# A change to a kernel

A Trainium2 kernel in raw Bass. Each change is traced through the code before it is run; then its result is given, and at the end why.

## The inputs

From the reference program:

~~~python
kernel_name = 'mk_seq_preln_d1_jaxref_r8_daf3a8'
~~~

The reference program's inputs, by name, type and shape:

~~~text
L0_attn_x: float32 [1, 2048, 256]
L0_attn_global_tokens: float32 [1, 16, 256]
L0_attn_ln_scale: float32 [256]
L0_attn_ln_bias: float32 [256]
L0_attn_Wq: float32 [256, 256]
L0_attn_Wk: float32 [256, 256]
L0_attn_Wv: float32 [256, 256]
L0_attn_Wo: float32 [256, 256]
L0_ffn_gate_w: float32 [64, 256]
L0_ffn_w_gate: float32 [64, 176, 256]
L0_ffn_w_up: float32 [64, 176, 256]
L0_ffn_w_down: float32 [64, 256, 176]
L0_ffn_sh_gate: float32 [352, 256]
L0_ffn_sh_up: float32 [352, 256]
L0_ffn_sh_down: float32 [256, 352]
~~~

## The kernel

This version passes the check below. Parts that the changes do not touch are left out, as marked.

~~~python
from contextlib import ExitStack
from itertools import groupby
import concourse.bass as bass
from concourse import mybir
F32 = mybir.dt.float32
BF16 = mybir.dt.bfloat16
I32 = mybir.dt.int32
U32 = mybir.dt.uint32
ALU = mybir.AluOpType
ACT = mybir.ActivationFunctionType
AX = mybir.AxisListType
P = 128
T, D = 2048, 256
NT = T // P
DC = D // P
H, HD, G, WIN = 16, 16, 16, 32
BLK = 64
NB = P // BLK
WK = WIN + BLK
NK = WK + G
RG = 4
NJ = H // RG
HV = HD + 1
EX, TOPK, F, FS = 64, 6, 176, 352
CAP = 2 * ((T * TOPK + EX - 1) // EX)
MAIN = 256
TPE = CAP // P
FT = F - P
W1C = 2 * P + 64 + FT
META = D
ROW = 272
ZW = 2176
ZN = EX * P * ROW // (P * ZW)
LN_EPS = 1e-5
SM_SCALE = float(HD) ** -0.5
NEG = -1e30
BIG = 1 << 15
UN = 4
YS = 6
LAST_C = 53
FC = 3
NL = 2
NTL = 4
NPAIR = (NT - NL - NTL) // 2
NTP = NTL // 2
NQ = NT // 4
WARM = (10, 3, 2)
PIECES = ((0, 1), (1, 3), (4, 4), (8, 4), (12, 4))
NORMED = (0, 1, NQ, 2 * NQ)
BY_DVE = range(2, 6)
FSP = FC * P
AHEAD = 12
FIXED = UN
LEVELS = ((1, 128), (2, 124), (2, 120), (1, 116), (1, 112), (8, 108), (8, 104), (7, 100), (8, 96), (7, 92),
          (2, 88), (7, 84), (3, 80), (2, 76), (1, 72))
BY_RANK = [P] * FIXED + [h for n, h in LEVELS for _ in range(n)]
RUNS = ((0, 20), (44, EX), (20, 44))
RANKS = [r for first, end in RUNS for r in range(first, end)]
HALF = [BY_RANK[r] for r in RANKS]
KEY = 1 << 18
WSLOT = 2 * W1C + 2 * D
class Step:
    def __init__(self, off, i=None, coef=0):
        self.off, self.i, self.coef = off, i, coef
    def __add__(self, n):
        return Step(self.off + n, self.i, self.coef)
    def __sub__(self, n):
        return self + -n
    def times(self, per, n=0):
        const = per * self.off + n
        return const if self.i is None else self.i * (per * self.coef) + const
    def turn(self, per, n=0, ring=UN):
        const = per * (self.off // ring) + n
        return const if self.i is None else self.i * (per * self.coef // ring) + const
    @property
    def slot(self):
        return self.off % UN
    @property
    def odd(self):
        return self.off % 2
    def first(self, n=1):
        return self.i is None and self.off < n
def build(nc, x, glob, ln_s, ln_b, wq, wk, wv, wo, gate, w1, w2, shg, shu, shd, out):
    rows = nc.dram_tensor("expert_rows", (EX * CAP, ROW), F32, kind="Internal").ap()
    acc_b = nc.dram_tensor("acc_b", (T, D), F32, kind="Internal").ap()
    acc_c = nc.dram_tensor("acc_c", (T, D), F32, kind="Internal").ap()
    with ExitStack() as ctx:
        def sb(name, shape, dt=F32):
            return ctx.enter_context(nc.sbuf_tensor(name, shape, dt))
        def sem(name):
            return ctx.enter_context(nc.semaphore(name))
        def sem2(name, n=2):
            return [sem(f"{name}{j}") for j in range(n)]
        PS = ctx.enter_context(nc.psum_tensor("PS", [P, 8, 512], F32))
        passed = sem("passed")
        def hold(e, sm, value):
            e.wait_ge(sm, value)
            if not isinstance(value, int):
                e.sem_inc(passed, 1)
# ... lines 100 to 113 left out
        XN = sb("XN", [P, 2, D])
# ... lines 115 to 130 left out
        QT = sb("QT", [P, 2, DC, NB, 2, BLK])
        KW = sb("KW", [P, 2, DC, NB, NK])
        VS = sb("VS", [P, UN, H, HV])
        VW = sb("VW", [P, UN, NB, H, HV])
        SMX = sb("SMX", [P, NT * D])
        SM = SMX[:, 0:2 * H * NK].rearrange("p (t h k) -> p t h k", t=2, h=H)
        XA = SMX[:, :].rearrange("p (t d) -> p t d", t=NT)
        smax = sb("smax", [P, 2, H])
        PT = sb("PT", [P, RG, NJ, P])
        rden = sb("rden", [P, H])
        AO = sb("AO", [P, 2, D])
        AOT = sb("AOT", [P, 2, DC, P])
        X1 = sb("X1", [P, NT, D])
        XR = sb("XR", [P, UN, ROW])
# ... lines 145 to 157 left out
        M = sb("M", [P, 2, EX], BF16)
# ... lines 159 to 164 left out
        tie = sb("tie", [EX, EX])
        room = sb("room", [1, EX])
        rank_at = sb("rank_at", [EX, EX])
        count_e = sb("count_e", [EX, 1])
# ... lines 169 to 180 left out
        TH = sb("TH", [P, FC, P])
        SG1 = sb("SG1", [P, FC, P])
        SH = sb("SH", [P, FC, P])
# ... lines 184 to 188 left out
        XG = sb("XG", [P, UN, 2, ROW])
        XET = sb("XET", [P, 2, DC, MAIN])
# ... lines 191 to 194 left out
        SL = sb("SL", [P, 2, 2, MAIN])
        HE = PT[:, :, :, :].rearrange("p g j q -> p (g j q)").rearrange("p (u t n) -> p u t n", u=UN, t=2)
        YE = sb("YE", [P, YS, 2, D])
        zero = sb("zero", [P, ZW])
        XB = sb("XB", [P, NT, D])
# ... lines 200 to 202 left out
        def w1_home(j):
            if j < UN:
                return W1[:, j]
            flat, k = lent[j - UN]
            return flat[:, k * WSLOT:k * WSLOT + 2 * W1C].rearrange("p (c n) -> p c n", c=DC)
        def w2_home(j):
            if j < UN:
                return W2[:, j]
            flat, k = lent[j - UN]
            return flat[:, k * WSLOT + 2 * W1C:(k + 1) * WSLOT].rearrange("p (t d) -> p t d", t=2)
# ... lines 213 to 261 left out
        silu_ready, h_ready = sem("silu_ready"), sem("h_ready")
        dn_done, y_ready = sem("dn_done"), sem("y_ready")
        y_stored = sem2("y_stored", YS)
        b_closed, out_closed = sem("b_closed"), sem("out_closed")
        c_back, b_back, out_back = sem("c_back"), sem2("b_back", 4), sem2("out_back", 4)
# ... lines 267 to 288 left out
        LB, LP, LC, LD, LE, LF = 1, 2, 3, 4, 5, 6
        def steps(step):
            for j in range(max(LP + NT + NPAIR + 1, NT + LF)):
                step(j)
        def normed(b):
            return sum(first <= b for first in NORMED)
        def live(b):
            return 0 <= b < NT
        def early(b):
            return 0 <= b < NL
        def pair_halves():
            yield 0, slice(0, 2)
            yield 1, slice(2, FC)
        def pair_ps(first, h):
            n = (2 - h) * 2 * P
            return PS[:, first + h, 0:n].rearrange("p (f t) -> p f t", t=2 * P)
        def pair_home(p):
            return (SG2, 6) if p in (NPAIR - 1, NPAIR + 1) else (SH2, 7)
        def vw_all(b):
            return 48 * (b // UN + 1) - (16 if b % UN == 0 else 0)
# ... lines 309 to 320 left out
        def rest_in_flight(engine, step):
            with engine.Fori(0, EX // AHEAD) as i:
                for j in range(AHEAD):
                    step(Step(EX + j, i, AHEAD))
            for p in range(EX + EX // AHEAD * AHEAD, 2 * EX):
                step(Step(p))
        def has(e, end):
            return e.i is not None or 0 <= e.off < end
        def even_half(e):
            return P
        def graded_half(e):
            return HALF[e.off]
        def moved(half):
            return (half + 15) // 16 * 16
        def home(e):
            return e.off % AHEAD
        def target(e):
            return e.off % 3 if e.i is not None or e.off <= LAST_C else e.off % 2
        def same_target(e):
            if e.i is None and e.off > LAST_C:
                n = 1
                while target(e - n) != target(e):
                    n += 1
                return e - n
            return e - 3
        def y_home(e):
            return e.off % YS
        def y_uses(j, end=EX):
            return (end - 1 - j) // YS + 1
        def adds_before(e, nt):
            return e.turn(32, 0, YS) if nt == 2 else e.turn(16, 16 * y_uses(y_home(e)), YS)
        def sums_before(e, nt):
            return e.times(2) if nt == 2 else e.times(1, EX)
        def tokens(v, b, n):
            return v[b * P:(b + n) * P, :].rearrange("(t p) d -> p t d", p=P)
        TAIL = (4, 7)
        NE = 3
        ctx.enter_context(nc.allow_low_precision(reason="whole numbers up to 16"))
        block = ctx.enter_context(nc.Block())
        def zero_piece(engine, t, k):
            dst = rows.rearrange("(e t p) r -> t e (p r)", t=TPE, p=P)[t].rearrange("e (h w) -> e h w", h=2)
            return engine.dma_start(dst[:, :, k * ZW:(k + 1) * ZW], zero[:, :])
        @block.sync
        def _(sp):
            def piece(q):
                t, n = PIECES[q]
                sp.dma_start(X1[:, t:t + n, :], x[t * P:(t + n) * P, :].rearrange("(t p) d -> p t d", p=P))\
                  .then_inc(x_loaded[q], 16)
            piece(0)
            sp.dma_start(lns[:, 0, :], ln_s).then_inc(ln_loaded, 16)
            sp.dma_start(lns[:, 1, :], ln_b).then_inc(ln_loaded, 16)
            for q in range(1, len(PIECES)):
                piece(q)
            chunk = "(c p) n -> p c n"
            for dst, src in ((wo_s, wo), (gate_s, gate)):
                sp.dma_start(dst[:, :, :], src.rearrange(chunk, p=P)).then_inc(wog_loaded, 16)
            sp.dma_start(shg_s[:, :, 0:FS], shg.rearrange(chunk, p=P)).then_inc(sh_loaded, 16)
            sp.dma_start(shu_s[:, :, 0:FS], shu.rearrange(chunk, p=P)).then_inc(sh_loaded, 16)
            sp.dma_start(shd_s[:, 0:2, :], shd[0:2 * P, :].rearrange(chunk, p=P)).then_inc(sh_loaded, 16)
            sp.dma_start(shd_s[0:FS - 2 * P, 2, :], shd[2 * P:FS, :]).then_inc(sh_loaded, 16)
            def weights(e, j):
                sp.dma_start(W1S[j], w1[bass.ds(e, 1)].rearrange("e p c n -> p (e c) n")).then_inc(ew_loaded[j], 16)
                sp.dma_start(W2S[j][:, 0, :], w2[bass.ds(e, 1), 0:P].rearrange("e p n -> p (e n)")).then_inc(ew_loaded[j], 16)
                sp.dma_start(W2S[j][0:FT, 1, :], w2[bass.ds(e, 1), P:F].rearrange("e p n -> p (e n)"))\
                  .then_inc(ew_loaded[j], 16)
            slots = rows.rearrange("(e s) r -> e s r", e=EX)
            def expert_rows(e, j, first, nt, half=P):
                h = moved(half)
                sp.dma_start(XG[0:h, j, 0:nt, :],
                             slots[bass.ds(e, 1), first:first + nt * h, :].rearrange("e (p t) r -> p (e t) r", t=nt))\
                  .then_inc(xg_loaded[j], 16)
            def expert(p):
                return sp.value_load(ids[0:1, bass.ds(p, 1)], min_val=0, max_val=EX - 1)
            def step(s):
                a = s
                if live(a):
                    sp.wait_ge(v_evac, a + 1)
                    if a >= UN:
                        sp.wait_ge(pv_done, RG * (a - UN + 1))
                    v = a % UN
                    sp.dma_start(VW[WIN:WK, v, 0], VS[0:BLK, a % UN]).then_inc(vw_loaded[v], 16)
                    sp.dma_start(VW[0:WK, v, 1], VS[BLK - WIN:P, a % UN]).then_inc(vw_loaded[v], 16)
                    if a > 0:
                        sp.dma_start(VW[0:WIN, v, 0], VS[P - WIN:P, (a - 1) % UN]).then_inc(vw_loaded[v], 16)
                if s == LF + 2:
                    for j in range(UN):
                        weights(j, j)
                if s == 2 * LF:
                    for t in range(TPE):
                        sp.wait_ge(tile_zeroed[t], 16 * ZN)
                    sp.wait_ge(sums_ready, 16 * 3)
            steps(step)
            sp.wait_ge(pt_done, RG * NT)
            sp.wait_ge(pv_done, RG * NT)
            sp.wait_ge(order_ready, 1)
            sp.wait_ge(routed, 1)
            for j in range(UN):
                expert_rows(j, j, 0, 2)
            for j in range(FIXED, AHEAD - 2):
                weights(expert(j), j)
            full = sp.value_load(crowded[0:1, 0:1], min_val=0, max_val=T)
            with sp.If(full < 1):
                for p in range(EX - UN):
                    sp.wait_ge(et_done, p + 1)
                    sp.wait_ge(idx_ready, p + 1)
                    n = p + UN
                    expert_rows(expert(n), n % UN, 0, 2, HALF[n])
                    if p < 2:
                        weights(expert(AHEAD - 2 + p), AHEAD - 2 + p)
                    elif p - 2 + AHEAD < EX:
                        sp.wait_ge(dn_done, p - 1)
                        weights(expert(p - 2 + AHEAD), (p - 2) % AHEAD)
            with sp.Else():
                for p in range(2):
                    sp.wait_ge(et_done, p + 1)
                    sp.wait_ge(idx_ready, p + 1)
                    expert_rows(expert(p + UN), p % UN, 0, 2)
                    weights(expert(AHEAD - 2 + p), AHEAD - 2 + p)
                with sp.Fori(0, EX // AHEAD - 1) as i:
                    for j in range(AHEAD):
                        hold(sp, et_done, i * AHEAD + (j + 3))
                        hold(sp, idx_ready, i * AHEAD + (j + 3))
                        expert_rows(expert(i * AHEAD + (j + 2 + UN)), (j + 2) % UN, 0, 2)
                        hold(sp, dn_done, i * AHEAD + (j + 1))
                        weights(expert(i * AHEAD + (j + AHEAD)), j)
                for p in range(EX - EX % AHEAD - AHEAD + 2, EX - UN):
                    sp.wait_ge(et_done, p + 1)
                    sp.wait_ge(idx_ready, p + 1)
                    expert_rows(expert(p + UN), p % UN, 0, 2)
                    if p - 2 + AHEAD < EX:
                        sp.wait_ge(dn_done, p - 1)
                        weights(expert(p - 2 + AHEAD), (p - 2) % AHEAD)
                def rest(p, j):
                    hold(sp, idx_ready, p + (EX - UN + 1))
                    hold(sp, dn_done, p + (EX - UN + 1))
                    e = expert(p)
                    expert_rows(e, j % UN, MAIN, 1)
                    weights(e, j % AHEAD)
                with sp.Fori(0, EX // AHEAD) as i:
                    for j in range(AHEAD):
                        rest(i * AHEAD + j, EX + j)
                for p in range(EX - EX % AHEAD, EX):
                    rest(p, EX + p)
                sp.wait_ge(order_ready, 1)
            last = Step(LAST_C)
            sp.wait_ge(y_stored[y_home(last)], last.turn(32, 32, YS))
            sp.wait_ge(dn_done, LAST_C + 2)
            sp.dma_start(XB[:, :, :], tokens(acc_c, 0, NT)).then_inc(c_back, 16)
            sp.wait_ge(b_closed, 1)
            for k in range(4):
                sp.dma_start(XA[:, k * NQ:(k + 1) * NQ, :], tokens(acc_b, k * NQ, NQ)).then_inc(b_back[k], 16)
            sp.wait_ge(out_closed, 1)
            sp.wait_ge(summed, 4)
            for k in range(4):
                sp.dma_start(XB[:, k * NQ:(k + 1) * NQ, :], tokens(out, k * NQ, NQ)).then_inc(out_back[k], 16)
            for k in range(4):
                sp.wait_ge(summed, 9 + k)
                sp.dma_start(tokens(out, k * NQ, NQ), X1[:, k * NQ:(k + 1) * NQ, :]).then_inc(out_stored, 16)
            sp.wait_ge(out_stored, 16 * 4)
        @block.tensor
        def _(pe):
            def warm(n):
                for _ in range(n):
                    pe.matmul(PS[0:WK, 5, 0:P], ident[:, 0:WK], ident[:, :], start=True, stop=True)
            pe.wait_ge(ident_ready, 1)
            warm(WARM[0])
            def global_keys():
                pe.wait_ge(gkv_loaded, 16 * 3)
                for c in range(DC):
                    for d in range(DC):
                        mm = pe.matmul(PS[:, 0, c * G:(c + 1) * G], wk_s[:, d, c * P:(c + 1) * P], gT[:, d, :],
                                       start=(d == 0), stop=(d == DC - 1))
                mm.then_inc(glob_done, 1)
            def global_values():
                for d in range(DC):
                    mm = pe.matmul(PS[WK:NK, 5, 0:D], gT[:, d, :], wv_s[:, d, :], start=(d == 0), stop=(d == DC - 1),
                                   tile_position=(0, WK))
                mm.then_inc(glob_done, 1)
            def queries_keys(a, e1):
                if a > 0:
                    pe.wait_ge(qk_evac, a)
                else:
                    pe.wait_ge(wq_loaded, 16)
                pe.wait_ge(xt_evac, a + 1)
                if early(e1):
                    pe.wait_ge(sg_ready, e1 + 1)
                for ps, w in ((Q_ps, wq_s), (K_ps, wk_s)):
                    for k in range(DC):
                        for m in range(DC):
                            mm = pe.matmul(ps[:, k, :], w[:, m, k * P:(k + 1) * P], xnT[:, a % 2, m, :],
                                           start=(m == 0), stop=(m == DC - 1))
                mm.then_inc(qk_done, 1)
            def step(s):
                a, b1, b2, c, d1, d2, e1, e2 = (s - k for k in (0, LB, LP, LC, LD, LE, LE, LF))
                if live(b1):
                    pe.wait_ge(qk_evac, b1 + 1)
                    if b1 == 0:
                        pe.wait_ge(glob_evac, 1)
                    else:
                        pe.wait_ge(s_read, RG * b1)
                    if b1 > 1:
                        pe.wait_ge(pt_evac, RG * (b1 - 1))
                    for half in range(2):
                        for k in range(DC):
                            for w in range(NB):
                                for g in (2 * half, 2 * half + 1):
                                    r = slice(32 * g, 32 * g + 32)
                                    mm = pe.matmul(S_ps[:, g, NB * k + w, :],
                                                   QT[r, b1 % 2, k, w].rearrange("p e q -> p (e q)"),
                                                   KW[r, b1 % 2, k, w, :], start=True, stop=True)
                        mm.then_inc(s_done, 1)
                if live(d1):
                    pe.wait_ge(x2_ready, d1 + 1)
                    if d1 > 0:
                        pe.wait_ge(gexp_ready, d1)
                        pe.wait_ge(topi_ready, d1)
                    if d1 > 1:
                        pe.wait_ge(pos_read, d1 - 1)
                    for k in range(DC):
                        mm = pe.transpose(X2T_ps[:, k, :], XR[:, d1 % UN, k * P:(k + 1) * P], ident[:, :])
                    mm.then_inc(x2t_done, 1)
                if live(a):
                    if a in BY_DVE:
                        pe.wait_ge(xn_by_dve, a - BY_DVE.start + 1)
                    else:
                        pe.wait_ge(xn_ready, a + 1 - (len(BY_DVE) if a >= BY_DVE.stop else 0))
                    if c >= 0:
                        pe.wait_ge(ao_ready, c + 1)
                    if a == 0:
                        pe.wait_ge(ident_ready, 1)
                    else:
                        pe.wait_ge(xt_evac, a)
                    for k in range(DC):
                        mm = pe.transpose(XT_ps[:, k, :], XN[:, a % 2, k * P:(k + 1) * P], ident[:, :])
                    mm.then_inc(xt_done, 1)
                    if a == 0:
                        global_keys()
                    elif a < LP:
                        warm(WARM[1])
                    if a < LP:
                        queries_keys(a, e1)
                if live(c):
                    pe.wait_ge(ao_ready, c + 1)
                    for k in range(DC):
                        mm = pe.transpose(AOT_ps[:, k, :], AO[:, c % 2, k * P:(k + 1) * P], ident[:, :])
                    mm.then_inc(aot_done, 1)
                if early(e2):
                    pe.wait_ge(sh_mul, e2 + 1)
                    for f in range(FC):
                        mm = pe.matmul(down_ps, SH[:, f, :], shd_s[:, f, :], start=(f == 0), stop=(f == FC - 1))
                    mm.then_inc(shd_done, 1)
                if early(e1):
                    pe.wait_ge(qk_evac, min(a, NT))
                    if e1 > 0:
                        pe.wait_ge(sg_ready, e1)
# ... lines 576 to 582 left out
                def transposes(n):
                    pe.wait_ge(exp_ready, RG * b2 + n + 1)
                    if live(b1):
                        pe.wait_ge(s_read, RG * b1 + n + 1)
                    if b2 > 0:
                        pe.wait_ge(pt_evac, RG * (b2 - 1) + n + 1)
                    for k in range(NJ):
                        mm = pe.transpose(PT_ps[:, n, k, :], SM[:, b2 % 2, NJ * n + k, :], ident[:, :])
                    mm.then_inc(pt_done, 1)
# ... lines 592 to 674 left out
            def pair_up(p, halves):
                b = NL + 2 * p
                if p > 0:
                    pe.wait_ge(sh2_ready, 2 * p)
                for h, fs in halves:
                    for f in range(fs.start, fs.stop):
                        for k in range(DC):
                            mm = pe.matmul(pair_ps(2, h)[:, f - fs.start, :], shu_s[:, k, f * P:(f + 1) * P],
                                           X2T[:, b:b + 2, k, :], start=(k == 0), stop=(k == DC - 1))
                    mm.then_inc(u2_done, 1)
# ... lines 685 to 698 left out
            B = NT - 1
            def placed(d2):
                pe.wait_ge(m_ready, d2 + 1)
                pe.wait_ge(macc_ready, d2)
                pe.wait_ge(pos_read, d2)
                pe.wait_ge(x1_ready, min(d2 + 2, NT))
                pe.matmul(last_pos_ps, tri[:, :], M[:, d2 % 2, :], start=True, stop=False)
                pe.matmul(last_pos_ps, ones[:, :], Macc[:, :], start=False, stop=True).then_inc(pos_done, 1)
            def rows_turned(d1):
                pe.wait_ge(x2_ready, d1 + 1)
                pe.wait_ge(gexp_ready, d1)
                pe.wait_ge(topi_ready, d1)
                pe.wait_ge(pos_read, B - 3)
                for k in range(DC):
                    mm = pe.transpose(X2T_ps[:, k, :], XR[:, d1 % UN, k * P:(k + 1) * P], ident[:, :])
                mm.then_inc(x2t_done, 1)
            def scored(d1):
                pe.wait_ge(x2t_evac, d1 + 1)
                for k in range(DC):
                    mm = pe.matmul(gate_ps, X2T[:, d1, k, :], gate_s[:, k, :], start=(k == 0), stop=(k == DC - 1))
                mm.then_inc(gate_done, 1)
            def attended_turned(c):
                pe.wait_ge(ao_ready, c + 1)
                for k in range(DC):
                    mm = pe.transpose(AOT_ps[:, k, :], AO[:, c % 2, k * P:(k + 1) * P], ident[:, :])
                mm.then_inc(aot_done, 1)
            def projected(c):
                pe.wait_ge(aot_evac, c + 1)
                pe.wait_ge(x1_ready, c)
                pe.wait_ge(pos_read, c - 1)
                for k in range(DC):
                    mm = pe.matmul(WO_ps, AOT[:, c % 2, k, :], wo_s[:, k, :], start=(k == 0), stop=(k == DC - 1))
                mm.then_inc(vo_done, 1)
            def turned(n):
                pe.wait_ge(exp_ready, RG * B + n + 1)
                pe.wait_ge(pt_evac, RG * (B - 1) + n + 1)
                for k in range(NJ):
                    mm = pe.transpose(PT_ps[:, n, k, :], SM[:, B % 2, NJ * n + k, :], ident[:, :])
                mm.then_inc(pt_done, 1)
# ... lines 738 to 797 left out
            def experts(nt, end, half):
                def rows_t(e):
                    h = half(e)
                    pe.wait_ge(xg_loaded[e.slot], e.turn(16, 16))
                    if not e.first(2):
                        pe.wait_ge(et_evac, e.times(1, -1))
                    for t in range(nt):
                        for d in range(DC):
                            mm = pe.transpose(PS[:, e.odd, d * MAIN + t * h:d * MAIN + (t + 1) * h],
                                              XG[0:h, e.slot, t, d * P:(d + 1) * P], ident[0:h, 0:h])
                    mm.then_inc(et_done, 1)
# ... lines 809 to 823 left out
                def down_head(e, opens):
                    j, h = home(e), half(e)
                    c = slice(e.odd * D, (e.odd + 1) * D)
                    for t in range(nt):
                        pe.matmul(PS[0:h, 5 + t, c], HE[:, e.slot, 0, t * h:(t + 1) * h], W2S[j][:, 0, :],
                                  start=opens, stop=False)
                def down_tail(e, closes):
                    j, h = home(e), half(e)
                    c = slice(e.odd * D, (e.odd + 1) * D)
                    for t in range(nt):
                        r = slice(64 * t, 64 * t + FT)
                        mm = pe.matmul(PS[0:h, 5 + t, c], HE[r, e.slot, 1, t * h:(t + 1) * h], W2S[j][r, 1, :],
                                       start=False, stop=closes)
                    mm.then_inc(dn_done, 1)
                def down(e):
                    pe.wait_ge(h_ready, e.times(2, 2))
                    pe.wait_ge(y_ready, sums_before(e, nt))
                    down_head(e, True)
                    down_tail(e, True)
                def down_two(e):
                    pe.wait_ge(h_ready, e.times(2, 4))
                    pe.wait_ge(w2_doubled, e.times(1, 2))
                    if not e.first():
                        pe.wait_ge(y_ready, sums_before(e, nt))
                    down_head(e, True)
                    down_head(e + 1, False)
                    down_tail(e, False)
                    down_tail(e + 1, True)
                def step_one(e):
                    if has(e + 1, end):
                        hidden(e + 1)
                    if has(e + 2, end):
                        rows_t(e + 2)
                    down(e)
                def step(e):
                    if has(e + 2, end):
                        hidden(e + 2)
                    if has(e + 4, end):
                        rows_t(e + 4)
                    if e.odd:
                        down_two(e - 1)
# ... lines 865 to 881 left out
            def closing():
                pair_gate(NPAIR)
                pair_up(NPAIR, pair_halves())
                pair_gate(NPAIR + 1)
                pair_down(NPAIR)
                pair_up(NPAIR + 1, pair_halves())
                pair_down(NPAIR + 1)
# ... lines 889 to 897 left out
        def _(act):
# ... lines 899 to 905 left out
            def normalise(a):
                if a in NORMED or a == BY_DVE.stop:
                    act.wait_ge(norm_ready, normed(a))
                if a >= 2:
                    act.wait_ge(xt_done, a - 1)
                act.activation(XN[:, a % 2, :], X1[:, a, :], ACT.Identity,
                               bias=shift1[:, a:a + 1], scale=scale1[:, a:a + 1]).then_inc(xn_ready, 1)
            normalise(0)
            def globals_in():
                act.wait_ge(glob_done, 1)
                gk = PS[:, 0, 0:DC * G].rearrange("p (c g) -> p c g", c=DC)
                for t in range(2):
                    for k in range(NB):
                        a = act.copy(KW[:, t, :, k, WK:NK], gk)
                a.then_inc(glob_evac, 1)
            def exps(b, g):
                act.wait_ge(max_ready, 2 * b + g // 2 + 1)
                for k in range(NJ):
                    h = NJ * g + k
                    i = act.activation(SM[:, b % 2, h], SM[:, b % 2, h], ACT.Exp, bias=smax[:, b % 2, h:h + 1])
                i.then_inc(exp_ready, 1)
            def pt_copies(b, first):
                for n in (first, first + 1):
                    act.wait_ge(pt_done, RG * b + n + 1)
                    if b > 0:
                        act.wait_ge(pv_done, RG * (b - 1) + n + 1)
                    act.copy(PT[0:NK, n], PT_ps[:, n]).then_inc(pt_evac, 1)
# ... lines 933 to 1018 left out
            B = NT - 1
            def rows_out(d1):
                act.wait_ge(x2t_done, d1 + 1)
                act.copy(X2T[:, d1], X2T_ps).then_inc(x2t_evac, 1)
            def attended_out(c):
                act.wait_ge(aot_done, c + 1)
                act.wait_ge(vo_done, c + LC - 1)
                act.copy(AOT[:, c % 2], AOT_ps).then_inc(aot_evac, 1)
            def router_exps(d1):
                act.wait_ge(gmax_ready, d1 + 1)
                act.wait_ge(topi_ready, d1 + 1)
                act.wait_ge(wts_ready, d1)
                act.activation(etop[:, :], top[:, 0:TOPK], ACT.Exp, bias=gmax[:, 0:1], accum_out=esum[:, 0:1])
                act.activation(gexp[:, :], gate_ps, ACT.Exp, bias=gmax[:, 0:1],
                               accum_out=gsum[:, 0:1]).then_inc(gexp_ready, 1)
            def pair_tanh(p):
                for h, fs in pair_halves():
                    act.wait_ge(g2_done, 2 * p + h + 1)
                    if p > 0:
                        act.wait_ge(sg2_ready, 2 * (p - 1) + h + 1)
                    act.activation(TH2[:, fs, :], pair_ps(0, h), ACT.Tanh, scale=0.5).then_inc(th2_ready, 1)
# ... lines 1040 to 1055 left out
            def experts(nt, end, half):
                def silus(e):
                    q, n = e.odd, nt * half(e)
                    act.wait_ge(gu_done, e.times(1, 1))
                    if not e.first(2):
                        act.wait_ge(h_ready, e.times(2, -2))
                    act.activation(SL[:, q, 0, 0:n], PS[:, 2 + q, 0:n], ACT.Silu).then_inc(silu_ready, 1)
                    act.wait_ge(gt_done, e.times(1, 1))
                    act.activation(SL[0:FT, q, 1, 0:n], PS[0:FT, TAIL[q], 0:n], ACT.Silu).then_inc(silu_ready, 1)
                def weighted(e):
                    h = half(e)
                    act.wait_ge(dn_done, e.times(1, 2 - e.odd if nt == 2 else 1))
                    act.wait_ge(idx_ready, e.times(1, 1))
                    if not e.first(YS):
                        act.wait_ge(y_stored[y_home(e)], adds_before(e, nt))
                    for t in range(nt):
                        act.mul(YE[0:h, y_home(e), t, :], PS[0:h, 5 + t, e.odd * D:(e.odd + 1) * D],
                                wsel[0:h, home(e), t:t + 1]).then_inc(y_ready, 1)
                def doubled(e):
                    j = home(e)
                    act.wait_ge(ew_loaded[j], e.turn(48, 48, AHEAD))
                    act.copy(W2S[j][64:64 + FT, 1, :], W2S[j][0:FT, 1, :]).then_inc(w2_doubled, 1)
                def step_one(e):
                    if has(e + 1, end):
                        silus(e + 1)
                    weighted(e)
                def step(e):
                    if has(e + 2, end):
                        silus(e + 2)
                        doubled(e + 2)
                    if e.odd:
                        weighted(e - 1)
                        weighted(e)
# ... lines 1089 to 1097 left out
            def closing():
                for p in range(NPAIR, NPAIR + NTP):
                    for h, fs in pair_halves():
                        act.wait_ge(g2_done, 2 * p + h + 1)
                        if p > NPAIR:
                            act.wait_ge(sh2_ready, 2 * (p - 1) + h + 1)
                        elif p > 0:
                            act.wait_ge(sg2_ready, 2 * (p - 1) + h + 1)
                        act.activation(TH2[:, fs, :], pair_ps(0, h), ACT.Silu).then_inc(th2_ready, 1)
# ... lines 1107 to 1115 left out
        def _(dve):
# ... lines 1117 to 1124 left out
                def __init__(self, sem, s, per, base=0):
                    self.sem, self.s, self.per, self.n, self.base = sem, s, per, 0, base
                def __call__(self, ins, held=False):
                    self.n += 1
                    ins.then_inc(self.sem, 1)
                    value = self.s.times(self.per, self.base + self.n)
                    if held:
                        hold(dve, self.sem, value)
                    else:
                        dve.wait_ge(self.sem, value)
                def end(self):
                    assert self.n == self.per, (self.n, self.per)
            def moments(q):
                first, n = PIECES[q]
                dve.wait_ge(x_loaded[q], 16)
                for t in range(first, first + n):
                    dve.bn_stats(stats[:, t, :], X1[:, t, :]).then_inc(stat1, 1)
                for t in range(first, first + n):
                    dve.wait_ge(stat1, t + 1)
                    dve.bn_aggr(mv1[:, t, :], stats[:, t, :]).then_inc(var1_ready, 1)
# ... lines 1145 to 1147 left out
            def global_values():
                dve.wait_ge(glob_done, 2)
                for t in range(UN):
                    for k in range(NB):
                        i = dve.tensor_copy(VW[WK:NK, t, k, :, 0:HD], PS[WK:NK, 5, 0:D].rearrange("p (h v) -> p h v", h=H))
                i.then_inc(glob_values, 1)
            def clear():
                dve.memset(Macc[:, :], 0.0)
                dve.memset(ones[:, :], 1.0)
                dve.memset(XR[:, :, META:ROW], 0.0)
                dve.memset(shg_s[:, :, FS:FSP], 0.0)
                dve.memset(shu_s[:, :, FS:FSP], 0.0)
                dve.memset(shd_s[FS - 2 * P:P, 2, :], 0.0)
            def split(v):
                return v.rearrange("p (c k) n -> p c k n", c=DC)
            linked = [0]
            def link(ins):
                linked[0] += 1
                ins.then_inc(dve_l, 1)
                dve.wait_ge(dve_l, linked[0])
            def signal(ins, sm, value):
                ins.then_inc(sm, 1)
                dve.wait_ge(sm, value)
# ... lines 1171 to 1182 left out
            def weights(d2):
                wts = XR[:, d2 % UN, META + TOPK:META + 2 * TOPK]
                dve.wait_ge(gexp_ready, d2 + 1)
                link(dve.scalar_tensor_tensor(out=wsum[:, :], in0=gsum[:, :], scalar=1e-20, in1=esum[:, :],
                                              op0=ALU.mult, op1=ALU.add))
                link(dve.reciprocal(winv[:, :], wsum[:, :]))
                dve.tensor_scalar(wts, etop[:, :], winv[:, 0:1], None, ALU.mult).then_inc(wts_ready, 1)
            def marks(d2, ps=pos_ps):
                dve.wait_ge(pos_done, d2 + 1)
                signal(dve.tensor_tensor(hotp[:, :, :], hot[:, d2 % 2],
                                         ps.unsqueeze(1).broadcast_to([P, TOPK, EX]), ALU.mult), pos_read, d2 + 1)
            def choice(d1):
                dve.wait_ge(gate_done, d1 + 1)
                if d1 > 0:
                    dve.wait_ge(gexp_ready, d1)
                link(dve.max(top[:, :], gate_ps))
                dve.tensor_scalar(gmax[:, :], top[:, 0:1], -1.0, None, ALU.mult).then_inc(gmax_ready, 1)
                signal(dve.max_index(topi[:, :], top[:, :], gate_ps), topi_ready, d1 + 1)
            def slots(d2):
                link(dve.tensor_reduce(place[:, :], hotp[:, :, :], AX.X, ALU.add))
                link(dve.tensor_scalar(over[:, :], place[:, :], float(CAP - 1), float(BIG), ALU.is_gt, ALU.mult))
                link(dve.scalar_tensor_tensor(out=slotf[:, :], in0=XR[:, d2 % UN, META:META + TOPK], scalar=float(CAP),
                                              in1=place[:, :], op0=ALU.mult, op1=ALU.add))
                if d2 >= UN:
                    dve.wait_ge(slot_stored[d2 % UN], 96 * (d2 // UN))
                signal(dve.tensor_tensor(slot[:, d2 % UN, :], slotf[:, :], over[:, :], ALU.add), slot_ready, d2 + 1)
# ... lines 1209 to 1219 left out
            def rows(c):
                dve.wait_ge(var_ready, c + 1)
                dve.wait_ge(rstd_ready, c + 1)
                if c >= UN:
                    dve.wait_ge(slot_stored[c % UN], 96 * (c // UN))
                dve.tensor_scalar(XR[:, c % UN, 0:D], X1[:, c, :], mv3[:, 0:1], rstd3[:, 0:1],
                                  ALU.subtract, ALU.mult).then_inc(x2_ready, 1)
            def attended(b2):
                dve.wait_ge(pv_done, RG * (b2 + 1))
                if b2 >= 2:
                    dve.wait_ge(aot_done, b2 - 1)
                link(dve.reciprocal(rden[:, :], O_ps[:, :, HD]))
                dve.tensor_tensor(AO[:, b2 % 2, :].rearrange("p (h v) -> p h v", h=H), O_ps[:, :, 0:HD],
                                  rden[:, :].unsqueeze(2).broadcast_to([P, H, HD]), ALU.mult).then_inc(ao_ready, 1)
# ... lines 1234 to 1306 left out
            def pair_add(p):
                dve.wait_ge(d2_done, p + 1)
                for t in range(2):
                    b = NL + 2 * p + t
                    dve.scalar_tensor_tensor(out=X1[:, b, :], in0=PS[:, pair_home(p)[1], t * D:(t + 1) * D],
                                             scalar=res_shift[:, b:b + 1], in1=X1[:, b, :],
                                             op0=ALU.add, op1=ALU.add).then_inc(sh_add, 1)
            def pair_product(p):
                for h, fs in pair_halves():
                    dve.wait_ge(th2_ready, 2 * p + h + 1)
                    if p > 0:
                        dve.wait_ge(sh2_ready, 2 * (p - 1) + h + 1)
                    dve.scalar_tensor_tensor(out=SG2[:, fs, :], in0=TH2[:, fs, :], scalar=1.0, in1=pair_ps(0, h),
                                             op0=ALU.add, op1=ALU.mult).then_inc(sg2_ready, 1)
            def pair_hidden(p):
                for h, fs in pair_halves():
                    dve.wait_ge(u2_done, 2 * p + h + 1)
                    dve.wait_ge(sg2_ready, 2 * p + h + 1)
                    if 0 < p < NPAIR - 1:
                        dve.wait_ge(d2_done, p)
                    dve.scalar_tensor_tensor(out=pair_home(p)[0][:, fs, :], in0=SG2[:, fs, :], scalar=0.5, in1=pair_ps(2, h),
                                             op0=ALU.mult, op1=ALU.mult).then_inc(sh2_ready, 1)
            for s in range(NT + 1):
                step(s)
            B = NT - 1
# ... lines 1332 to 1375 left out
            def order():
                dve.wait_ge(order_done, 1)
                link(dve.tensor_tensor(excess[:, :], sorted_ps, room[:, :], ALU.subtract))
                link(dve.tensor_reduce(most[:, :], excess[:, :], AX.X, ALU.max))
                link(dve.tensor_scalar(spill[:, :], most[:, :], 0.0, None, ALU.max))
                link(dve.tensor_copy(crowded[:, :], spill[:, :]))
                link(dve.tensor_copy(ids[:, :], order_ps[0:1, :]))
                dve.tensor_copy(by_rank[:, :], order_ps).then_inc(order_ready, 1)
# ... lines 1384 to 1394 left out
            def experts(nt, end, half):
# ... lines 1396 to 1415 left out
                def rows_t(e):
                    n = nt * half(e)
                    dve.wait_ge(et_done, e.times(1, 1))
                    if not e.first(2):
                        dve.wait_ge(gt_done, e.times(1, -1))
                    dve.tensor_copy(XET[:, e.odd, :, 0:n],
                                    PS[:, e.odd, :].rearrange("p (c n) -> p c n", c=DC)[:, :, 0:n]).then_inc(et_evac, 1)
                def product(e):
                    q, n = e.odd, nt * half(e)
                    dve.wait_ge(silu_ready, e.times(2, 1))
                    if not e.first(UN):
                        dve.wait_ge(dn_done, e.times(1, 1 - UN))
                    dve.tensor_tensor(HE[:, e.slot, 0, 0:n], SL[:, q, 0, 0:n], PS[:, 2 + q, MAIN:MAIN + n], ALU.mult)\
                       .then_inc(h_ready, 1)
                def tail_products(e):
                    q, h = e.odd, half(e)
                    dve.wait_ge(silu_ready, e.times(2, 2))
                    for t in range(nt):
                        c = slice(t * h, (t + 1) * h)
                        i = dve.tensor_tensor(HE[64 * t:64 * t + FT, e.slot, 1, c], SL[0:FT, q, 1, c],
                                              PS[64:64 + FT, TAIL[q], c], ALU.mult)
                    i.then_inc(h_ready, 1)
                lead = nt
                def ahead(e):
                    if has(e, end):
                        product(e)
                    if has(e + lead, end):
                        rows_t(e + lead)
                    if has(e, end):
                        tail_products(e)
                        choices(e)
                def step(e):
                    ahead(e + nt)
# ... lines 1449 to 1451 left out
                if nt == 2:
                    pair_add(NPAIR - 2)
                    pair_add(NPAIR - 1)
                choices(first)
                product(first)
                if nt == 1:
                    tail_products(first)
                    rest_in_flight(dve, step)
                else:
                    rows_t(first + 2)
                    tail_products(first)
                    ahead(first + 1)
                    in_flight(dve, step, half is even_half)
            def tail_product(p):
                hid = pair_home(p)[0]
                for h, fs in pair_halves():
                    dve.wait_ge(th2_ready, 2 * p + h + 1)
                    dve.wait_ge(u2_done, 2 * p + h + 1)
                    dve.tensor_tensor(hid[:, fs, :], TH2[:, fs, :], pair_ps(2, h), ALU.mult).then_inc(sh2_ready, 1)
            def closing():
                def add_quarter(k, part, nth):
                    x1 = X1[:, k * NQ:(k + 1) * NQ, :]
                    signal(dve.tensor_tensor(x1, x1, part[:, k * NQ:(k + 1) * NQ, :], ALU.add), summed, nth)
                dve.wait_ge(d2_done, NPAIR)
                dve.wait_ge(c_back, 16)
                for k in range(4):
                    add_quarter(k, XB, 1 + k)
                tail_product(NPAIR)
                for k in range(4):
                    dve.wait_ge(b_back[k], 16)
                    add_quarter(k, XA, 5 + k)
                tail_product(NPAIR + 1)
                for k in range(3):
                    dve.wait_ge(out_back[k], 16)
                    add_quarter(k, XB, 9 + k)
                pair_add(NPAIR)
                pair_add(NPAIR + 1)
                dve.wait_ge(sh_add, NT)
                dve.wait_ge(out_back[3], 16)
                add_quarter(3, XB, 12)
            with dve.If(full < 1):
                experts(2, EX, graded_half)
                closing()
            with dve.Else():
                experts(2, EX, even_half)
                experts(1, 2 * EX, even_half)
                dve.wait_ge(order_ready, 1)
                closing()
        @block.gpsimd
        def _(pool):
            count = [0]
            def link(ins):
                count[0] += 1
                ins.then_inc(cst, 1)
                pool.wait_ge(cst, count[0])
            pool.memset(power[:, :], -0.5)
            link(pool.memset(ident[:, :], 0.0))
            pool.affine_select(out=ident[:, :], in_=ident[:, :], compare_op=ALU.not_equal, fill=1.0, base=0,
                               pattern=[[-1, P]], channel_multiplier=1).then_inc(ident_ready, 1)
            pool.iota(iota_e[:, :], pattern=[[1, EX]], base=0, channel_multiplier=0, allow_small_or_imprecise_dtypes=True)
            pool.iota(token1[:, :], pattern=[[P, NT]], base=1, channel_multiplier=1,
                      allow_small_or_imprecise_dtypes=True).then_inc(init_done, 1)
            def norms(first, n):
                r = slice(first, first + n)
                mean, var, p = mv1[:, r, 0], mv1[:, r, 1], power[:, 0:n]
                pool.wait_ge(var1_ready, first + n)
                link(pool.tensor_scalar(vt1[:, r], var, 1.0 + LN_EPS, LN_EPS * LN_EPS, ALU.mult, ALU.add))
                pool.tensor_scalar(neg1[:, r], mean, -1.0, None, ALU.mult)
                link(pool.tensor_tensor(scale1[:, r], vt1[:, r], p, ALU.pow))
                pool.tensor_tensor(shift1[:, r], neg1[:, r], scale1[:, r], ALU.mult).then_inc(norm_ready, 1)
            def residual_norms(first, n):
                r = slice(first, first + n)
                var, p = mv1[:, r, 1], power[:, 0:n]
                link(pool.tensor_scalar(rt2[:, r], var, LN_EPS, None, ALU.add))
                link(pool.tensor_tensor(rt1[:, r], rt2[:, r], p, ALU.pow))
                pool.tensor_tensor(res_shift[:, r], neg1[:, r], rt1[:, r], ALU.mult)
                pool.tensor_scalar(res_scale[:, r], rt1[:, r], 1.0, None, ALU.add).then_inc(res_ready, 1)
            norms(0, 1)
            pool.memset(tri[:, :], 1.0)
            link(pool.memset(mask[:, :, :], 0.0))
            for e in range(2):
                mk = mask[e * BLK:(e + 1) * BLK, :, 0:WK]
                link(pool.affine_select(out=mk, in_=mk, compare_op=ALU.is_gt, fill=NEG, base=0,
                                        pattern=[[0, NB], [1, WK]], channel_multiplier=-1))
                link(pool.affine_select(out=mk, in_=mk, compare_op=ALU.is_ge, fill=NEG, base=WIN,
                                        pattern=[[0, NB], [-1, WK]], channel_multiplier=1))
            pool.memset(mask[:, 0, 0:WIN], NEG).then_inc(mask_ready, 1)
            norms(1, NQ - 1)
            link(pool.affine_select(out=tri[:, :], in_=tri[:, :], compare_op=ALU.is_gt, fill=0.0, base=0,
                                    pattern=[[1, P]], channel_multiplier=-1))
            pool.wait_ge(zero_ready, 1)
            pool.wait_ge(wq_loaded, 16)
            pool.wait_ge(wog_loaded, 16 * 2)
            for k in range(ZN):
                zero_piece(pool, 0, k).then_inc(tile_zeroed[0], 16)
            norms(NQ, NQ)
            norms(2 * NQ, 2 * NQ)
            residual_norms(0, NQ)
            residual_norms(NQ, NT - NQ)
            for k in range(ZN):
                zero_piece(pool, 1, k).then_inc(tile_zeroed[1], 16)
            def order_constants():
                pool.memset(YE[:, UN:YS, :, :], 0.0)
                pool.iota(expert_col[:, :], pattern=[[0, P]], base=0, channel_multiplier=1, allow_small_or_imprecise_dtypes=True)
                link(pool.iota(tie[:, 0:FIXED], pattern=[[-1, FIXED]], base=FIXED, channel_multiplier=0,
                               allow_small_or_imprecise_dtypes=True))
                pool.tensor_scalar(tie[:, 0:FIXED], tie[:, 0:FIXED], float(KEY), None, ALU.mult)
                first = 0
                for h, run in groupby(HALF):
                    n = len(list(run))
                    pool.memset(room[:, first:first + n], 2.0 * h)
                    first += n
                first = 0
                for rank_0, end in RUNS:
                    n = end - rank_0
                    pool.iota(rank_at[:, first:first + n], pattern=[[1, n]], base=rank_0, channel_multiplier=0,
                              allow_small_or_imprecise_dtypes=True)
                    first += n
                pool.iota(tie[:, FIXED:EX], pattern=[[-1, EX - FIXED]], base=EX - 1 - FIXED, channel_multiplier=0,
                          allow_small_or_imprecise_dtypes=True).then_inc(order_const, 1)
            def step(s):
                b1, c, d1, d2 = s - LB, s - LC, s - LD, s - LE
                def root(c):
                    pool.wait_ge(var_ready, c + 1)
                    if c > 0:
                        pool.wait_ge(x2_ready, c)
                    pool.tensor_tensor(rstd3[:, :], veps[:, :], power[:, 0:1], ALU.pow).then_inc(rstd_ready, 1)
                if live(c) and c < NT - 1:
                    root(c)
                if s == LF + 3:
                    order_constants()
                if c * 2 in range(ZN):
                    for k in (2 * c, 2 * c + 1):
                        zero_piece(pool, 2, k).then_inc(tile_zeroed[2], 16)
                if live(d1):
                    if d1 >= UN:
                        pool.wait_ge(slot_stored[d1 % UN], 96 * (d1 // UN))
                    pool.tensor_copy(XR[:, d1 % UN, META + 2 * TOPK:META + 2 * TOPK + 1], token1[:, d1:d1 + 1])\
                        .then_inc(token_ready, 1)
                if live(d2):
                    pool.wait_ge(pos_done, d2 + 1)
                    pool.wait_ge(m_ready, d2 + 1)
                    if d2 > 0:
                        pool.wait_ge(macc_ready, d2)
                    pool.tensor_tensor(Macc[:, :], Macc[:, :], M[:, d2 % 2, :], ALU.add).then_inc(macc_ready, 1)
                    if d2 < TPE:
                        pool.wait_ge(tile_zeroed[d2], 16 * ZN)
                    pool.wait_ge(slot_ready, d2 + 1)
                    pool.wait_ge(wts_ready, d2 + 1)
                    pool.wait_ge(token_ready, d2 + 1)
                    if live(b1 + 1):
                        pool.wait_ge(s_done, 2 * (b1 + 2))
                    elif b1 >= NT:
                        pool.wait_ge(pv_done, RG * NT)
                    for k in range(TOPK):
                        if c == NT - 1 and k == TOPK // 2:
                            root(c)
                        pool.indirect_dma_start(rows, bass.IndirectOffsetOnAxis(ap=slot[:, d2 % UN, k:k + 1], axis=0),
                                                XR[:, d2 % UN, :], None, bounds_check=EX * CAP - 1,
                                                oob_is_err=False).then_inc(slot_stored[d2 % UN], 16)
            steps(step)
            for t in range(UN):
                pool.wait_ge(slot_stored[t], 96 * NT // UN)
            pool.sem_inc(routed, 1)
            pool.wait_ge(order_ready, 1)
            full = pool.value_load(crowded[0:1, 0:1], min_val=0, max_val=T)
            def added(e, target, nt, h):
                for t in range(nt):
                    hold(pool, y_ready, sums_before(e, nt) + (t + 1))
                    pool.indirect_dma_start(target, bass.IndirectOffsetOnAxis(ap=dest[0:h, home(e), t:t + 1], axis=0),
                                            YE[0:h, y_home(e), t, :], None, bounds_check=T - 1, oob_is_err=False,
                                            compute_op=ALU.add).then_inc(y_stored[y_home(e)], 16)
            def main(e, h):
                hold(pool, idx_ready, e.times(1, 1))
                if not e.first(3):
                    before = same_target(e)
                    hold(pool, y_stored[y_home(before)], before.turn(32, 32, YS))
                added(e, (acc_b, out, acc_c)[target(e)], 2, h)
            def main_even(e):
                main(e, P)
            def main_graded(e):
                main(e, moved(HALF[e.off]))
            def rest(e):
                hold(pool, idx_ready, e.times(1, 1))
                before = e - 1
                hold(pool, y_stored[y_home(before)], before.turn(16, 16 * y_uses(y_home(before)) + 16, YS))
                added(e, acc_b, 1, P)
            pool.wait_ge(sums_ready, 16 * 3)
            def landed(nt):
                for j in range(YS):
                    uses = y_uses(j) if nt == 2 else y_uses(j, 2 * EX)
                    pool.wait_ge(y_stored[j], 16 * (uses + y_uses(j)))
            with pool.If(full < 1):
                in_flight(pool, main_graded, False)
            with pool.Else():
                in_flight(pool, main_even, True)
                landed(2)
                rest_in_flight(pool, rest)
                landed(3)
            last_b = Step(EX - 2)
            pool.wait_ge(y_stored[y_home(last_b)], last_b.turn(32, 32, YS))
            pool.sem_inc(b_closed, 1)
            landed(2)
            pool.sem_inc(out_closed, 1)
def kernel(**inputs):
    import numpy as _np
    import concourse.bacc as _bacc
    from concourse import mybir as _mybir
    from concourse.bass_utils import run_bass_kernel_spmd as _run
    a = {k: _np.asarray(v) for k, v in inputs.items()}
    wg = a["L0_ffn_w_gate"].transpose(0, 2, 1)
    wu = a["L0_ffn_w_up"].transpose(0, 2, 1)
    w1 = _np.zeros((EX, D, W1C), wg.dtype)
    w1[:, :, 0:P] = wg[:, :, 0:P]
    w1[:, :, P:2 * P] = wu[:, :, 0:P]
    w1[:, :, 2 * P:2 * P + FT] = wg[:, :, P:F]
    w1[:, :, 2 * P + 64:W1C] = wu[:, :, P:F]
    data = [
        ("x", a["L0_attn_x"].reshape(T, D)), ("glob", a["L0_attn_global_tokens"].reshape(G, D).T),
        ("ln_s", a["L0_attn_ln_scale"].reshape(DC, P).T), ("ln_b", a["L0_attn_ln_bias"].reshape(DC, P).T),
        ("wq", a["L0_attn_Wq"].T), ("wk", a["L0_attn_Wk"].T), ("wv", a["L0_attn_Wv"].T), ("wo", a["L0_attn_Wo"].T),
# ... lines 1673 to 1679 left out
    for name, v in data:
        v = _np.ascontiguousarray(v)
        arrays[f"in_{name}"] = v
        args.append(nc.dram_tensor(f"in_{name}", v.shape, _mybir.dt.from_np(v.dtype), kind="ExternalInput").ap())
    args.append(nc.dram_tensor("out", (T, D), F32, kind="ExternalOutput").ap())
# ... lines 1685 to 1688 left out
~~~

## The check

Each version is built for the chip and then run in the instruction-level simulator with its race detector on. The run must end, and the outputs must be finite and agree with the reference within bounds. A version can fail by a data race, a semaphore race, a deadlock, NaN or inf, wrong values, a read of memory that it has not written, or a refusal by the build. The simulator fills memory that was never written with NaN and refuses most reads of bytes that still belong to an earlier tile.

## Change 1, to the kernel above

~~~diff
--- before.py
+++ after.py
@@ -1559,7 +1559,7 @@
                 first = 0
                 for h, run in groupby(HALF):
                     n = len(list(run))
-                    pool.memset(room[:, first:first + n], 2.0 * h)
+                    pool.memset(room[:, first:first + n], 1.0)
                     first += n
                 first = 0
                 for rank_0, end in RUNS:
~~~

### Trace

1. The diff has one hunk, in `order_constants()` on the gpsimd queue. The value stored by `pool.memset(room[:, first:first + n], 2.0 * h)` becomes `1.0`. It touches `room` ([1, EX], F32, SBUF). Shape, slice walk, semaphores and instruction count are unchanged.

2. Coverage and legality. `HALF` has 64 entries: 4 fixed plus 60 from `LEVELS` (1+2+2+1+1+8+8+7+8+7+2+7+3+2+1 = 60). The `groupby` runs still cover columns 0 to 63, so nothing stays unwritten. A float memset into F32 SBUF on gpsimd is legal. `order_const` still follows on the last iota. This closes.

3. Does the number matter? `order()` does `excess = sorted_ps - room`, takes the maximum, clamps it at 0 and copies it to `crowded`. Before, `room` was 256 for rank 0 down to 144 for the last ranks. Now it is 1 everywhere. The tokens make 2048*6 = 12288 assignments over 64 experts, 192 on average, so the largest count is at least 192 and `most` is at least 191. `full` lies between 191 and 2047, inside `max_val=T`. Every printed `If(full < 1)` goes to `Else`. The engines read the same `crowded`, so they agree on the branch.

4. Does the fallback lose rows? CAP = 384 and TPE = 3. The first phase reads rows 0 to 255 per expert with `half` = P, and `rest` reads `MAIN` = 256 to 383. This covers all slots, so no value fault follows from the row ranges.

5. Sync queue, main phase. p = 0, 1 load rows for experts 4, 5 and weights for ranks 10, 11. The Fori has 64//12 - 1 = 4 trips: i=0, j=0 waits `dn_done` 1 and loads the weights of `expert(12)` into home 0; i=3, j=11 waits 48 and loads those of `expert(59)` into home 11. Then p = 50 to 59 load rows 54 to 63, and p = 50 to 53 load weights 60 to 63 into homes 0 to 3. Slots agree with `e.slot`.

6. Sync queue, second phase. `rest(0, 64)` waits `dn_done` 61 and fills home 64%12 = 4, last used by step 52. Middle trip p = 24 waits 85 and fills home 4, last used by step 76. Last trips p = 60, 61, 62, 63 wait 121, 122, 123, 124 and fill homes 4, 5, 6, 7 for steps 124 to 127. No cycle appears in these waits.

7. Gpsimd totals. For each YE home, main adds 32 per use and rest adds 16. `landed(3)` waits 16*(uses to 128 + uses to 64), the same sum. `b_closed` and `out_closed` follow. Rest adds go to `acc_b`, so `acc_c` is complete after the main phase. No hang and no accumulator fault here.

8. What guards the `acc_c` read-back on the sync queue after `Else`? `order_ready` 1 is long met. `y_stored[5]` >= 32*8+32 = 288 belongs to step 53. `dn_done` >= 55 belongs to step 54. Then `sp.dma_start(XB[:, :, :], tokens(acc_c, 0, NT))` goes out. After the fallback the queue has seen only `dn_done` 124, so steps 124 to 127 may not have run.

9. Does XB hold weights then? `lent` is left out. The printed homes take `flat[:, k * WSLOT:...]`, with WSLOT = 2*368 + 512 = 1248 floats. XB has 4096 floats, room for three slots. The eight lent slots need such buffers: SMX gives three, `zero` and VW one each, XB the other three. The `dn_done` wait of 55 fits this: in the graded branch homes 4, 5, 6 are last used by 52, 53, 54, while every other lent home is used later. The mapping is inferred from these printed numbers.

10. With homes 4 to 6 in XB, the fallback reuses them for steps 124, 125 and 126. `weights` for those steps is issued without a completion wait on sync, then the XB load is issued. The Trainium skill's DMA page states that two DMAs on one queue are not ordered in their writes and that only the completion semaphore orders them. TensorE also reads these homes in `down_head` and `down_tail` for 124 to 126, while the XB write needs only 55. Neither pair is ordered. The graded branch is safe because homes 4 to 6 have no use after 54.

11. Remaining places: the XA read-back waits `b_closed`, which follows `landed(3)`, so every step is done by then. That closes.

12. Weighing: the edit itself is clean, but it forces the fallback, whose tail meets an XB read-back guarded for the graded branch only. The forecast is an unordered write into bytes still used as expert weights. Wrong values could follow but would be met later. The doubt is the unseen `lent` line.

Verdict before the run: it fails with a data race (chance of passing: 30 in 100).

### Result

The version failed with a data race.

~~~text
RaceCondition: Single-core race (core 0)
WRITE(XB) without proper synchronization with prior op READ(XB) which is PE instruction #3037, but this WRITE is only synchronized with PE instructions through #3028. The current op is SDMA packets on HWDGE queue of SP (qSPDynamicHW) engines 0,1,2,3,4,5,6,7,8,9,10,11,12,13,14,15 (#572 on engine 0).
Prior Instruction I-9092 :  PE Matmult wait:S[y_ready]>=188 out=[dt.float32@PS_set+2560:[[4096, 128], [1, 256]]] in=[dt.float32@XB_set+736:[[4096, 128], [1, 256]], dt.float32@PT_set:[[2048, 128], [1, 128]]] start_tensor_calc=True stop_tensor_calc=False tile_size=(128, 128) tile_position=(0, 0) 
Current Instruction I-4282 :  SP DMACopy wait:S[dn_done]>=55 out=[dt.float32@XB_set:[[4096, 128], [256, 16], [1, 256]]] in=[dt.float32@acc_c_set:[[256, 128], [32768, 16], [1, 256]]] queue=qSPDynamicHW mode=Copy oob_is_err=True cce_op=AluOpType.bypass single_packet=False ant_dge_precooked=True  update:S[c_back]+=16
~~~

## Trying a fix

Step 10 found this. In the prior instruction, `y_ready` 188 makes it step 124's `down_head`; `XB_set+736` is 2 * W1C, so home 4 lies first in XB. The current DMA's `dn_done` 55 cannot cover it. The fallback must wait for all 128 steps.

~~~diff
--- before.py
+++ after.py
@@ -462,4 +462,5 @@
                 for p in range(EX - EX % AHEAD, EX):
                     rest(p, EX + p)
+                sp.wait_ge(dn_done, 2 * EX)
                 sp.wait_ge(order_ready, 1)
             last = Step(LAST_C)
~~~

`dn_done` reaches 128 only after step 127's `down_tail`, so every expert matmul, and the weight loads it awaited, precedes the XB write. The sync queue has by then issued every row and weight load of the fallback, so the wait should close no cycle. The graded branch is unchanged. The remaining risk is a second fault in the left-out parts of the fallback or its closing. Chance of passing: 84 in 100.

The patched version passed the check.

The run confirms the patch: it cures the fault in the simulator, and the patched version was not run on a chip. "The fallback must wait for all 128 steps" is too strong. The read named needs 125 completions, and 127 would likely do if XB holds homes 4 to 6, which rests on the left-out `lent`.

## Why change 1 failed

The rule that decides the case is the one in the message: a write must be synchronised with the prior read of the same bytes. A wait already met by an earlier use of a home does not cover a later use. Before the change the fallback was not taken, and in the graded branch home 4 has its last use in step 52, inside the 55; the fallback already had the fault, unexercised. A chip could be harmed, since the Trainium skill's overview says engines synchronise only through semaphores: expert weights could be overwritten with `acc_c` data.

The trace in hindsight. The forecast before the change was right. Steps 8 to 10 decided it. Step 9 rested on the left-out `lent` line. The message confirms home 4 at the start of XB; homes 5 and 6 in XB remain likely, as no message names them. Step 3's "144 for the last ranks" is slightly off: `LEVELS` gives the half of 72 to one rank alone, and the argument does not need it. The unordered pair of weight DMA and XB load in step 10 is likely too for homes 5 and 6. For home 4 it is probably ordered: `step_one` calls `hidden(e + 1)` before `down(e)`, and the printed `down` has no wait on `ew_loaded`, so the left-out `hidden(124)` probably waits for those weights before `dn_done` reaches 124. The patched version closes both pairs, provided that, as is likely, each step's matmuls wait for their weights.

To carry over. When a change can alter which branch runs, trace the newly taken branch to its end. For each write after the join, check that its wait, together with the waits its queue has passed in that branch, covers that branch's last use of the bytes written.
